# A change to a kernel

A Trainium2 kernel in raw Bass. Each change is traced through the code before it is run; then its result is given, and at the end why.

## The inputs

The reference program's inputs, by name, type and shape:

~~~text
x: float32 [1, 2048, 256]
ctx_1024: float32 [1, 1601, 256]
g_xattn: float32 [1]
g_ffn: float32 [1]
L0_xattn_Wq: float32 [16, 256, 64]
L0_xattn_Wk: float32 [16, 256, 64]
L0_xattn_Wv: float32 [16, 256, 64]
L0_xattn_Wo: float32 [1024, 256]
L0_ffn_w_gate: float32 [768, 256]
L0_ffn_w_up: float32 [768, 256]
L0_ffn_w_down: float32 [256, 768]
~~~

## The kernel

This version passes the check below. Parts that the changes do not touch are left out, as marked.

~~~python
import concourse.bass as bass
from concourse import mybir
from contextlib import ExitStack
import numpy as np
F32 = mybir.dt.float32
F32R = mybir.dt.float32r
I16 = mybir.dt.int16
I32 = mybir.dt.int32
ALU = mybir.AluOpType
ACT = mybir.ActivationFunctionType
AX = mybir.AxisListType
S = 2048
T = 1601
M = 256
H = 16
D = 64
F = 768
BLOCK = 32
P = 128
KT = M // P
FT = F // P
PAIRS = H // 2
CHUNK = 512
CHUNKS = S // CHUNK
TOK = S // P
TT = -(-T // P)
TLAST = T - (TT - 1) * P
TE = T + 1
STEPS = CHUNKS * TT
HALF = 400
MPIECES = [(0, HALF), (HALF, HALF), (2 * HALF, HALF + 2), (TE - HALF - 2, HALF + 2)]
UNITS = (TOK // CHUNKS) * len(MPIECES)
RING = 4
APART = 2 * P
SCALE = float(D) ** -0.5
EPS = 1e-5
ROUND = 1.5 * 2.0 ** 23
QMAX = 2.0 ** 15 - 1
WMAX = 2.0 ** 3 - 1
TINY = 1e-12
SIG = 65536.0
N_TURNED = 24
ACT_TURNED = [0, 2, 4, 6, 8]
DVE_TURNED = [n for n in range(N_TURNED) if n not in ACT_TURNED]
N_WT = 8
N_DN = 3
W_STEPS = 12
WEIGHTS_AT = [i for i in range(1, STEPS) if i % TT not in (2, 9)][:2 * W_STEPS]
TURNED_AT = [36, 37, 38, 39, 48, 49, 50, 51]
LAYERNORM_AT = [36, 37, 40, 44, 48, 50]
ACT_ROUNDS = [0, 1, 3, 4]
X, GATE, UP, GS, OUT = range(5)
OUT3 = ["D3'", "Oa3'", "Ob3'"]
PREP = [f"{k}{n}" for k in "KQV" for n in range(4)]
BEFORE_M = ["K0", "K1", "K2", "K3", "Q0"]
WITHIN_M = {2: "Q1", 6: "V0", 10: "V1", 14: "V2"}
PROLOGUE = BEFORE_M + [WITHIN_M[n] for n in sorted(WITHIN_M)] + ["T0"]
D_AT, OA_AT, OB_AT, T_AT = (2, 14), (6, 18), (8, 20), (9, 21)
PREP_AT = {0: "V3+", 7: "V0", 10: "K0", 12: "K1", 19: "V1", 22: "K2", 24: "K3",
           26: "Q0", 33: "V2", 36: "Q1", 38: "Q2", 48: "Q3"}
FULL = dict(PREP_AT)
for _c in range(CHUNKS):
    _d = "3'" if _c == 0 else str(_c - 1)
    FULL.update({2 * TT * (_c // 2) + _at[_c % 2]: _n for _at, _n in (
        (D_AT, "D" + _d), (OA_AT, "Oa" + _d), (OB_AT, "Ob" + _d), (T_AT, f"T{(_c + 1) % CHUNKS}"))})
assert len(FULL) == 4 * CHUNKS + len(PREP)
FIRST = {i: n for i, n in FULL.items() if n != "Ob3'"}
FIRST.update({D_AT[0]: "Q2+", OA_AT[0]: "Q3+"})
LAST = {i: n for i, n in FULL.items() if n not in PREP + ["T0"]}
LAST.update({i: f"W{n}" for n, i in enumerate(TURNED_AT)})
assert len(LAST) == 4 * CHUNKS + N_WT
TWO_UNITS = [3, 2, 2, 4, 3, 2, 2, 2, 2, 3, 3, 2, 2]
EARLY = sum(TWO_UNITS[-2:])
def desk_order(first=False, last=False):
    return FIRST if first else LAST if last else FULL
def desk_before(p, name):
    def at(order):
        return [order[i] for i in sorted(order)].index(name)
    if isinstance(p, int) and p == -1:
        return PROLOGUE.index(name)
    if isinstance(p, int) and p == 0:
        return len(PROLOGUE) + at(FIRST)
    ahead = len(PROLOGUE) + len(FIRST) - len(FULL)
    if isinstance(p, int) and p == PAIRS:
        return ahead + len(FULL) * (PAIRS - 1) + len(LAST) + OUT3.index(name)
    return p * len(FULL) + (ahead + at(LAST if isinstance(p, int) and p == PAIRS - 1 else FULL))
def prepared(p, name, b):
    return (p, 1 - b) if name.endswith("+") else (p + 1, b)
def units_of_two(d, last=False):
    cycle, n = d // TT, d % TT
    at = EARLY + sum(TWO_UNITS[:n])
    out = [(2 * cycle + 1 + u // UNITS, u % UNITS) for u in range(at, at + TWO_UNITS[n])]
    return [(c, u) for c, u in out if not (last and c >= CHUNKS)]
def quarters_at(d, first=False):
    return [(c, q) for c in range(1 if first else 0, CHUNKS) for q in range(4)
            if TT * (c // 2) + D_AT[c % 2] // 2 + q // 2 == d]
assert sum(TWO_UNITS) == 2 * UNITS
def gated_block(nc, x, ctx, g_xattn, g_ffn, wq, wk, wv, wo, w_gate, w_up, w_down, out):
    whole = ExitStack()
    with whole:
        def sem(name):
            return whole.enter_context(nc.semaphore(name))
        def keep(name, shape, dt=F32):
            return whole.enter_context(nc.sbuf_tensor(name, shape, dt))
# ... lines 105 to 130 left out
        def sb(name, shape, dt=F32):
            return att.enter_context(nc.sbuf_tensor(name, shape, dt))
        def pair_buffers(b):
            q_hi.append(sb(f"q_hi{b}", [P, S], F32R))
            q_lo.append(sb(f"q_lo{b}", [P, S], F32R))
            k_hi.append(sb(f"k_hi{b}", [P, TE], F32R))
            d_hi.append(sb(f"d_hi{b}", [P, TE], F32R))
            d_lo.append(sb(f"d_lo{b}", [P, TE], F32R))
            v_pair.append(sb(f"v_pair{b}", [P, TT, P]))
        q_hi, q_lo, k_hi, d_hi, d_lo, v_pair = [], [], [], [], [], []
        pair_buffers(0)
        xnT = sb("xnT", [P, KT, S])
        ctxT = sb("ctxT", [P, KT, TE])
        pair_buffers(1)
        ctx_nat = [v_pair[b][:, :, :] for b in range(2)]
        k_all = sb("k_all", [P, APART + TE])
        psum_p = sb("psum_p", [P, 2, 2 * CHUNK])
        o_sb = sb("o_sb", [P, 2, CHUNK])
        shift = sb("shift", [P, 2, CHUNK], F32R)
        shift_one = sb("shift_one", [P, P], F32R)
        w_qkv = [sb(f"w_{n}", [P, KT, P]) for n in "qkv"]
        w_o = sb("w_o", [P, M])
        mx = sb("mx", [P, 2, TOK // CHUNKS, len(MPIECES)])
        nm = sb("nm", [P, 2 * TOK // CHUNKS])
        nmT = sb("nmT", [2 * TOK // CHUNKS, P], F32R)
        att.close()
        ffn = ExitStack()
        def sf(name, shape, dt=F32):
            return ffn.enter_context(nc.sbuf_tensor(name, shape, dt))
        def one_after_the_other(first, *then):
            with ExitStack() as scope:
                buffer = scope.enter_context(nc.sbuf_tensor(*first))
# ... lines 163 to 179 left out
        xq_hi = sf("xq_hi", [P, KT, S], F32R)
# ... lines 181 to 185 left out
        sc = [whole.enter_context(nc.psum_tensor(f"scores{b}", [P, 2 * CHUNK], F32)) for b in range(2)]
        mb = whole.enter_context(nc.psum_tensor("mb", [P, 2 * CHUNK], F32))
        ob = whole.enter_context(nc.psum_tensor("ob", [P, CHUNK], F32))
        desk = whole.enter_context(nc.psum_tensor("desk", [P, CHUNK], F32))
        quad = [sc[n // 2][:, (n % 2) * CHUNK:(n % 2 + 1) * CHUNK] for n in range(4)]
# ... lines 191 to 193 left out
        wq_in, wk_in, wv_in = sem("wq_in"), sem("wk_in"), sem("wv_in")
        wo_in, shift_in = sem("wo_in"), sem("shift_in")
        consts, ident0 = sem("consts"), sem("ident0")
        stats, sd_ready, rs_ready, xn_ready = sem("stats"), sem("sd_ready"), sem("rs_ready"), sem("xn_ready")
        tg_ready, table_in = sem("tg_ready"), sem("table_in")
        turned = sem("turned")
        took_act, took_dve = sem("took_act"), sem("took_dve")
        desk_full, desk_free = sem("desk_full"), sem("desk_free")
        hi_ready, zeroed = sem("hi_ready"), sem("zeroed")
        head_zero, k_copied, k_apart, d_ready = sem("head_zero"), sem("k_copied"), sem("k_apart"), sem("d_ready")
        max_full, max_free, nm_ready = sem("max_full"), sem("max_free"), sem("nm_ready")
        sc_full, exp_done, pv_done = sem("sc_full"), sem("exp_done"), sem("pv_done")
        added, den_inv = sem("added"), sem("den_inv")
        o_copied = sem("o_copied")
# ... lines 208 to 226 left out
        def turned_from(n):
            if n < 8:
                kt, c = n // 4, n % 4
                tiles = range(4 * c, min(4 * c + 4, TT))
                return [(ctx_nat[kt][0:key_tile(t), t, :], key_tile(t)) for t in tiles], ctx_in[kt], 32
            if n < 24:
                kt, c = n % 2, n % 8 // 2
                src = [((xn if n < 16 else xn2)[:, 4 * c + j, kt * P:(kt + 1) * P], P) for j in range(4)]
                return (src, xn_ready, 4 * c + 4) if n < 16 else (src, xq_ready[c % 2], c // 2 + 1)
        def weights_from(n):
            if n < 8:
                base, kt, g = n // 4 * FT, n % 4 // 2, n % 2
                return [w_nat[:, base + 3 * g + j, kt * P:(kt + 1) * P] for j in range(3)], W_STEPS * (n // 4 + 1)
            outs = wd_nat[:, :, :].rearrange("p (o a) m -> p o (a m)", o=M // P)
            return [outs[:, o, k * P:(k + 1) * P]
                    for k in (2 * (n - N_WT), 2 * (n - N_WT) + 1) for o in range(M // P)], 3 * W_STEPS
        def turned_to(n):
            kt, c = (n // 4, n % 4) if n < 8 else (n % 2, n % 8 // 2)
            dst = ctxT if n < 8 else xnT if n < 16 else xq_hi
            if n < 8 and c == 3:
                return ctxT[:, kt, c * CHUNK:T], TLAST, ctxT[:, kt, T:TE]
            return dst[:, kt, c * CHUNK:(c + 1) * CHUNK], CHUNK
# ... lines 249 to 255 left out
        def result(j):
            return (quad + [mb[:, 0:CHUNK], mb[:, CHUNK:], ob[:, :], desk[:, :]])[j % 8][:, 0:M]
        def key_tile(t):
            return TLAST if t == TT - 1 else P
        def k_cols(c):
            return c * CHUNK, min(CHUNK, TE - c * CHUNK)
        block = whole.enter_context(nc.Block())
        @block.sync
        def _(sp):
# ... lines 265 to 270 left out
            def load(k, q):
                n = "qkv".index(k)
                for h in range(2):
                    sp.dma_start(w_qkv[n][:, :, h * D:(h + 1) * D], (wq_v, wk_v, wv_v)[n][q, :, :, h, :])\
                      .then_inc((wq_in, wk_in, wv_in)[n], 16)
            def send_shift(p, c):
                sp.wait_ge(desk_free, desk_before(p, f"T{c}") + 1)
                for h in range(2):
                    sp.dma_start(shift[h * D:h * D + 1, c % 2, :].bitcast(F32),
                                 nmT[4 * h:4 * h + 4, :].bitcast(F32)).then_inc(shift_in, 16)
            def window(p, b, first=False, last=False):
                if not last:
                    sp.wait_ge(desk_full, desk_before(p, "V3+") + 1)
                    load("k", p + 1)
                    load("v", p + 1)
                    if first:
                        sp.wait_ge(desk_full, desk_before(p, "Q3+") + 1)
                    load("q", p + 1)
                else:
                    sp.wait_ge(pv_done, p * STEPS)
                    sp.dma_start(w_nat[:, 0:FT, :], w_gate.rearrange("(j p) m -> p j m", p=P)).then_inc(wf_in[0], 16)
                    sp.dma_start(w_nat[:, FT:2 * FT, :], w_up.rearrange("(j p) m -> p j m", p=P)).then_inc(wf_in[1], 16)
                if not first:
                    sp.wait_ge(desk_full, desk_before(p, "Ob3'") + 1)
                    sp.dma_start(w_o[:, :], wo_v[p]).then_inc(wo_in, 16)
                for c in range(1, CHUNKS):
                    send_shift(p, c)
                if not last:
                    send_shift(p, 0)
# ... lines 300 to 305 left out
            sp.dma_start(gates[:, 1:2], g_ffn.unsqueeze(0).broadcast_to([P, 1])).then_inc(g_in, 16)
            sp.dma_start(w_o[:, :], wo_v[0]).then_inc(wo_in, 16)
            sp.wait_ge(zeroed, 4)
            send_shift(-1, 0)
# ... lines 310 to 313 left out
            window(PAIRS - 1, 1, last=True)
            sp.wait_ge(desk_full, desk_before(PAIRS, "Ob3'") + 1)
            sp.dma_start(wd_nat[:, :, :].rearrange("p (o a) m -> p o (a m)", o=M // P),
                         w_down.rearrange("(o p) m -> p o m", p=P)).then_inc(wf_in[2], 16)
# ... lines 318 to 353 left out
            def window(p):
                for i in range(STEPS):
                    add(p, i)
# ... lines 357 to 369 left out
        def _(act):
            def take_turned(n, dst, cols, extra=None):
                act.wait_ge(turned, n + 1)
                last = nc.scalar.activation(dst, quad[n % 4][:, 0:cols], ACT.Copy)
                if extra is not None:
                    last = nc.scalar.activation(extra, quad[n % 4][:, cols - 1:cols], ACT.Copy)
                last.then_inc(took_act, 1)
            def desk_piece(p, name, b):
                k = name[0]
                n = int(name[1]) if k in "QKVT" else 0
                prologue = isinstance(p, int) and p == -1
                bank = prologue_bank(name) if prologue else desk
                if k == "Q":
                    _, to = prepared(p, name, b)
                    c0 = n * CHUNK
                    act.wait_ge(desk_full, desk_before(p, name) + 1)
                    nc.scalar.activation(q_hi[to][:, c0:c0 + CHUNK], bank[:, :], ACT.Copy).then_inc(hi_ready, 1)
                if k == "K":
                    q, to = prepared(p, name, b)
                    c0, w = k_cols(n)
                    copied = k_all[:, APART + c0:APART + c0 + w]
                    act.wait_ge(desk_full, desk_before(p, name) + 1)
                    nc.scalar.activation(copied, bank[:, 0:w], ACT.Copy).then_inc(k_copied, 1)
                    act.wait_ge(k_copied, q * 4 + (n + 1))
                    nc.scalar.activation(k_hi[to][:, c0:c0 + w], copied, ACT.Copy).then_inc(hi_ready, 1)
                if k == "W":
                    dst, w = weights_to(int(name[1:]))
                    act.wait_ge(desk_full, desk_before(p, name) + 1)
                    nc.scalar.activation(dst, desk[:, 0:w], ACT.Copy)\
                       .then_inc(w_split, 1)
                if k == "V":
                    _, to = prepared(p, name, b)
                    act.wait_ge(desk_full, desk_before(p, name) + 1)
                    if n < 3:
                        nc.scalar.activation(v_pair[to][:, 4 * n:4 * n + 4, :],
                                             bank[:, :].rearrange("p (a d) -> p a d", d=P), ACT.Copy)\
                          .then_inc(desk_free, 1)
                    else:
                        nc.scalar.activation(v_pair[to][0:TLAST, TT - 1, :], bank[0:TLAST, 0:P], ACT.Copy)\
                          .then_inc(desk_free, 1)
                if k == "T":
                    act.wait_ge(desk_full, desk_before(p, name) + 1)
                    if not (isinstance(p, int) and p == -1):
                        act.wait_ge(shift_in, p * (32 * CHUNKS) + 32 * (n or CHUNKS))
                    nc.scalar.activation(nmT[:, :], bank[0:2 * TOK // CHUNKS, 0:P], ACT.Copy).then_inc(desk_free, 1)
            act.wait_ge(consts, 1)
            nc.scalar.activation(sd[:, 0:1], epst[:, :], ACT.Sqrt).then_inc(table_in, 1)
            for n in range(0, 8, 2):
                take_turned(n, *turned_to(n))
            for name in PROLOGUE:
                if name == "K2":
                    act.wait_ge(stats, TOK)
                    act.wait_ge(table_in, 1)
                    nc.scalar.activation(sd[:, :], mv[:, :, 1], ACT.Sqrt, bias=epst[:, :]).then_inc(sd_ready, 1)
                    act.wait_ge(g_in, 32)
                    nc.scalar.activation(tg[:, :], gates[:, :], ACT.Tanh).then_inc(tg_ready, 1)
                if name == "Q0":
                    take_turned(8, *turned_to(8))
                desk_piece(-1, name, 0)
            def exp(p, i):
                rows = key_tile(i % TT)
                act.wait_ge(sc_full, p * STEPS + (i + 1))
                if not (isinstance(p, int) and p == 0 and i < RING):
                    act.wait_ge(pv_done, p * STEPS + (i - RING + 1))
                    act.wait_ge(added, p * STEPS + (i - RING + 1))
                nc.scalar.activation(ring[0:rows, i % RING, :], sc[i % 2][0:rows, :], ACT.Exp, scale=SCALE)\
                  .then_inc(exp_done, 1)
            def copy_o(p, c):
                act.wait_ge(pv_done, p * STEPS + TT * (c + 1))
                if c < 2:
                    if not (isinstance(p, int) and p == 0):
                        act.wait_ge(desk_full, desk_before(p - 1, "Ob2") + 1 if c == 0 else desk_before(p, "Ob3'") + 1)
                else:
                    act.wait_ge(desk_full, desk_before(p, f"Ob{c - 2}") + 1)
                nc.scalar.activation(o_sb[:, c % 2, :], ob[:, :], ACT.Copy).then_inc(o_copied, 1)
            def window(p, b, first=False, last=False):
                order = desk_order(first, last)
                for d in range(STEPS // 2):
                    exp(p, 2 * d)
                    exp(p, 2 * d + 1)
                    middle = d and 2 * d % TT == 0
                    if middle:
                        copy_o(p, 2 * d // TT - 1)
                    if 2 * d in order:
                        desk_piece(p, order[2 * d], 1 - b)
                    if (2 * d + 1) % TT == 0:
                        copy_o(p, (2 * d + 1) // TT - 1)
                    if 2 * d + 1 in order:
                        desk_piece(p, order[2 * d + 1], 1 - b)
                copy_o(p, CHUNKS - 1)
# ... lines 460 to 466 left out
            for n in range(16, N_TURNED):
                if n % 4 == 0:
                    c = n % 8 // 2
                    xc = xn2[:, 4 * c:4 * c + 4, :]
                    act.wait_ge(x_cen, 4 * c + 4)
                    nc.scalar.activation(xc, xc, ACT.Copy, bias=ROUND).then_inc(xq_ready[0], 1)
                dst, cols = turned_to(n)
                act.wait_ge(turned, n + 1)
                nc.scalar.activation(dst, quad[n % 4], ACT.Copy, bias=-ROUND).then_inc(x_split, 1)
            def take_product(n):
                dst, m = (gate, n) if n < 4 * FT else (up, n - 4 * FT)
# ... lines 478 to 518 left out
        def _(dve):
            def layernorm_stats(tiles, base):
                for j in tiles:
                    if base == 0 and j % 4 == 0:
                        dve.wait_ge(x_in[j // 4], 16)
                    nc.vector.bn_stats(st[:, j, :], xacc[:, j, :]).then_inc(ln_stats, 1)
                for j in tiles:
                    dve.wait_ge(ln_stats, base + j + 1)
                    nc.vector.bn_aggr(mv[:, j, :], st[:, j, :]).then_inc(stats, 1)
            def take_turned(n, dst, cols, extra=None):
                dve.wait_ge(turned, n + 1)
                last = nc.vector.tensor_copy(dst, quad[n % 4][:, 0:cols])
                if extra is not None:
                    last = nc.vector.tensor_copy(extra, quad[n % 4][:, cols - 1:cols])
                last.then_inc(took_dve, 1)
            def unit_max(g, n, deep):
                bank = mpair[(g * UNITS + n) % 3] if deep else mpair[0]
                j, u = n // 4, n % 4
                if n == 0 and not (isinstance(g, int) and g == 0):
                    dve.wait_ge(nm_ready, g)
                dve.wait_ge(max_full, g * UNITS + (n + 1))
                nc.vector.tensor_reduce(mx[:, :, j, u], bank[:, :, 0:MPIECES[u][1]], AX.X, ALU.max)\
                  .then_inc(max_free, 1)
                if n == UNITS - 1:
                    dve.wait_ge(max_free, g * UNITS + UNITS)
                    nc.vector.tensor_reduce(nm[:, :], mx[:, :, :, :].rearrange("p h j u -> p (h j) u"), AX.X,
                                            ALU.max, negate=True).then_inc(nm_ready, 1)
            def desk_piece(p, name, b):
                k = name[0]
                if k in "QK":
                    q, to = prepared(p, name, b)
                    n = int(name[1])
                    bank = prologue_bank(name) if isinstance(p, int) and p == -1 else desk
                if k == "Q":
                    cols = slice(n * CHUNK, (n + 1) * CHUNK)
                    dve.wait_ge(hi_ready, q * 8 + (PREP.index(name[:2]) + 1))
                    nc.vector.tensor_tensor(q_lo[to][:, cols], bank[:, :], q_hi[to][:, cols].bitcast(F32),
                                            ALU.subtract).then_inc(desk_free, 1)
                if k == "K":
                    c0, w = k_cols(n)
                    if isinstance(p, int) and p == -1 and n == 0:
                        dve.wait_ge(head_zero, 1)
                    dve.wait_ge(k_copied, q * 4 + (n + 1))
                    nc.vector.tensor_tensor(bank[:, 0:w], bank[:, 0:w], k_all[:, c0:c0 + w], ALU.subtract)\
                      .then_inc(k_apart, 1)
                    dve.wait_ge(k_apart, q * 4 + (n + 1))
                    nc.vector.tensor_copy(d_hi[to][:, c0:c0 + w], bank[:, 0:w]).then_inc(d_ready, 1)
                    dve.wait_ge(d_ready, q * 4 + (n + 1))
                    nc.vector.tensor_tensor(d_lo[to][:, c0:c0 + w], bank[:, 0:w],
                                            d_hi[to][:, c0:c0 + w].bitcast(F32), ALU.subtract).then_inc(desk_free, 1)
                if k == "O":
                    c, u = int(name[2]), "ab".index(name[1])
                    dve.wait_ge(desk_full, desk_before(p, name) + 1)
                    dst = xacc[:, 4 * c + 2 * u:4 * c + 2 * u + 2, :]
                    bank = mb[:, u * CHUNK:(u + 1) * CHUNK] if isinstance(p, int) and p == PAIRS else desk[:, :]
                    nc.vector.scalar_tensor_tensor(out=dst, in0=bank.rearrange("p (a m) -> p a m", m=M),
                                                   scalar=tg[:, 0:1], in1=dst, op0=ALU.mult, op1=ALU.add)\
                      .then_inc(desk_free, 1)
                if k == "W":
                    n = int(name[1:])
                    hi, w = weights_to(n)
                    lo = w_lo[:, n // 4, n % 4 // 2, 3 * P * (n % 2):3 * P * (n % 2 + 1)]
                    dve.wait_ge(w_split, n + 1)
                    nc.vector.tensor_tensor(lo, desk[:, 0:w], hi.bitcast(F32), ALU.subtract).then_inc(desk_free, 1)
            def normalise(done, q, p, name):
                cols = slice(q * P, (q + 1) * P)
                if q == 0:
                    dve.wait_ge(desk_full, desk_before(p, name) + 1)
                    dve.wait_ge(o_copied, done + 1)
                nc.vector.reciprocal(desk[:, cols], desk[:, cols]).then_inc(den_inv, 1)
                dve.wait_ge(den_inv, done * 4 + (q + 1))
                o = o_sb[:, int(name[1]) % 2, cols]
                op = nc.vector.tensor_tensor(o, o, desk[:, cols], ALU.mult)
                if q == 3:
                    op.then_inc(desk_free, 1)
                elif isinstance(p, int) and p == PAIRS:
                    op.then_inc(o_norm, 1)
            def quantise_weights(step):
                n, k, half = step // W_STEPS, step % W_STEPS // 2, step % 2
# ... lines 598 to 619 left out
            def second_layernorm(tiles, p, name):
                dve.wait_ge(desk_free, desk_before(p, name) + 1)
                layernorm_stats(tiles, TOK)
                tiles = slice(tiles[0], tiles[-1] + 1)
                nc.vector.tensor_reduce(hi_x[:, tiles], xacc[:, tiles, :], AX.X, ALU.max).then_inc(x_range, 1)
                nc.vector.tensor_reduce(lo_x[:, tiles], xacc[:, tiles, :], AX.X, ALU.min).then_inc(x_range, 1)
            for n in range(1, 8, 2):
                take_turned(n, *turned_to(n))
            layernorm_stats(range(TOK), 0)
            for name in ("K0", "K1"):
                desk_piece(-1, name, 0)
            dve.wait_ge(sd_ready, 1)
            nc.vector.reciprocal(rs[:, :], sd[:, :]).then_inc(rs_ready, 1)
            dve.wait_ge(rs_ready, 1)
            for j in range(TOK):
                nc.vector.tensor_scalar(xn[:, j, :], xacc[:, j, :], mv[:, j, 0:1], rs[:, j:j + 1],
                                        ALU.subtract, ALU.mult).then_inc(xn_ready, 1)
                if j == 7:
                    take_turned(9, *turned_to(9))
            for name in ("K2", "K3"):
                desk_piece(-1, name, 0)
            for n in range(10, 14):
                take_turned(n, *turned_to(n))
            desk_piece(-1, "Q0", 0)
            for n in range(14, 16):
                take_turned(n, *turned_to(n))
            for n in range(UNITS):
                unit_max(0, n, True)
                if WITHIN_M.get(n) == "Q1":
# ... lines 649 to 651 left out
            def window(p, b, first=False, last=False):
                order = desk_order(first, last)
                held = None
                for d in range(STEPS // 2):
                    units, quarters = units_of_two(d, last), quarters_at(d, first)
                    def normalise_one():
                        if quarters:
                            c, q = quarters.pop(0)
                            normalise(p * CHUNKS + (c - 1), q, p, "D3'" if c == 0 else f"D{c - 1}")
                    second = quarters and quarters[0][1] > 0
                    for chunk, n in units[:1]:
                        unit_max(p * CHUNKS + chunk, n, False)
                    if held:
                        desk_piece(*held)
                    if second:
                        normalise_one()
                    for chunk, n in units[1:3]:
                        unit_max(p * CHUNKS + chunk, n, False)
                    if 2 * d in order:
                        desk_piece(p, order[2 * d], 1 - b)
                    normalise_one()
                    for chunk, n in units[3:]:
                        unit_max(p * CHUNKS + chunk, n, False)
                    if not second:
                        normalise_one()
                    held = (p, order[2 * d + 1], 1 - b) if 2 * d + 1 in order else None
                    for i in (2 * d, 2 * d + 1):
                        if last and i in WEIGHTS_AT:
                            quantise_weights(WEIGHTS_AT.index(i))
                        if last and i in LAYERNORM_AT:
                            half = LAYERNORM_AT.index(i)
                            second_layernorm(range(2 * half, 2 * half + 2), p, f"Ob{half // 2}")
                if last:
                    desk_piece(*held)
            dve.wait_ge(tg_ready, 1)
            window(0, 0, first=True)
            with dve.Fori(0, PAIRS // 2 - 1) as n:
# ... lines 689 to 693 left out
            for name in OUT3[1:]:
                desk_piece(PAIRS, name, 0)
                if name[0] == "O":
                    first_tile = TOK - 4 + 2 * "ab".index(name[1])
                    second_layernorm(range(first_tile, first_tile + 2), PAIRS, name)
            def lane_maxima(n, it, src):
                nc.vector.tensor_reduce(lanes[:, n, it:it + 1], src, AX.X, ALU.max,
                                        apply_absolute_value=True).then_inc(lane_max, 1)
            def global_scales(k, n, m):
# ... lines 703 to 707 left out
                nc.vector.scalar_tensor_tensor(out=raw[:, n:m], in0=big[:, n:m], scalar=1.0 / QMAX,
                                               in1=unit[:, n:m], op0=ALU.mult, op1=ALU.mult).then_inc(gm_step, 1)
                dve.wait_ge(gm_step, 5 * k + 2)
                nc.vector.tensor_scalar(sc1[:, n:m, 0], raw[:, n:m], TINY, None, ALU.max).then_inc(gm_step, 1)
# ... lines 712 to 791 left out
            global_scales(4, OUT, OUT + 1)
            nc.vector.tensor_scalar(tgs[:, :], tg[:, 1:2], scb[:, OUT, 0:1], None, ALU.mult).then_inc(gm_unit, 1)
            for it in range(FT):
                g = gate[:, it, :]
                if it in ACT_ROUNDS:
                    dve.wait_ge(o_rnd, ACT_ROUNDS.index(it) + 1)
                else:
                    nc.vector.tensor_scalar(g, g, scb[:, OUT, 1:2], ROUND, ALU.mult, ALU.add).then_inc(o_rnd2, 1)
                    dve.wait_ge(o_rnd2, it + 1 - sum(1 for t in ACT_ROUNDS if t < it))
                nc.vector.tensor_scalar(g, g, ROUND, None, ALU.subtract).then_inc(o_quant, 1)
            dve.wait_ge(gm_unit, 4)
            for j in range(TOK):
                dve.wait_ge(dn_full, j + 1)
                nc.vector.scalar_tensor_tensor(out=xacc[:, j, :], in0=result(j), scalar=tgs[:, :],
                                               in1=xacc[:, j, :], op0=ALU.mult, op1=ALU.add).then_inc(dn_free, 1)
        @block.tensor
        def _(pe):
            def mm(out_, lhsT, rhs, start=True, stop=True, onto=False):
                return nc.tensor.matmul(out_, lhsT, rhs, start=start, stop=stop, skip_group_check=onto)
            def copied_out(n):
                if n in ACT_TURNED:
                    pe.wait_ge(took_act, ACT_TURNED.index(n) + 1)
                else:
                    pe.wait_ge(took_dve, DVE_TURNED.index(n) + 1)
            def turn(n):
                src, ready, value = turned_from(n)
                pe.wait_ge(ready, value)
                if n >= 4:
                    copied_out(n - 4)
                at = 0
                for ap, rows in src:
                    last = nc.tensor.transpose(quad[n % 4][:, at:at + rows], ap, ident[0:rows, 0:rows])
                    at += rows
                last.then_inc(turned, 1)
            def desk_piece(p, name, b):
                k = name[0]
                n = int(name[1:].rstrip("'+")) if k in "QKVTDW" else 0
                bank = prologue_bank(name) if isinstance(p, int) and p == -1 else desk
                if k in "QKV":
                    q, _ = prepared(p, name, b)
                    if n == 0:
                        pe.wait_ge({"Q": wq_in, "K": wk_in, "V": wv_in}[k], q * 32 + 32)
                if k == "W":
                    src, value = weights_from(n)
                    pe.wait_ge(w_step, value)
                if k == "D":
                    done = p * STEPS + (0 if name.endswith("'") else TT * (n + 1))
                    pe.wait_ge(added, done)
                if k == "O":
                    n = int(name[2])
                    if not name.endswith("'"):
                        pe.wait_ge(wo_in, p * 16 + 16)
                if k == "T":
                    pe.wait_ge(nm_ready, p * CHUNKS + ((n or CHUNKS) + 1))
                if k == "W":
                    pe.wait_ge(desk_free, desk_before(p, name))
                    for j, ap in enumerate(src):
                        last = nc.tensor.transpose(desk[:, j * P:(j + 1) * P], ap, ident[:, :])
                elif not (isinstance(p, int) and p == -1):
                    pe.wait_ge(desk_free, desk_before(p, name))
                elif name[0] in "VT":
                    pe.wait_ge(desk_free, desk_before(p, name))
                elif desk_before(p, name) >= 4:
                    pe.wait_ge(desk_free, desk_before(p, name) - 3)
                if k in "QK":
                    src, w = (xnT, w_qkv[0]) if k == "Q" else (ctxT, w_qkv[1])
                    c0, cols = (n * CHUNK, CHUNK) if k == "Q" else k_cols(n)
                    for kt in range(KT):
                        last = mm(bank[:, 0:cols], w[:, kt, :], src[:, kt, c0:c0 + cols], kt == 0, kt == KT - 1)
                if k == "V":
                    for t in range(4 * n, min(4 * n + 4, TT)):
                        rows = key_tile(t)
                        for kt in range(KT):
                            last = mm(bank[0:rows, (t % 4) * P:(t % 4 + 1) * P], ctxT[:, kt, t * P:t * P + rows],
                                      w_qkv[2][:, kt, :], kt == 0, kt == KT - 1)
                if k == "T":
                    last = nc.tensor.transpose(bank[0:2 * TOK // CHUNKS, 0:P], nm[:, :], ident[:, :])
                if k == "D":
                    for h in range(2):
                        last = mm(desk[h * D:(h + 1) * D, :], ones[:, :],
                                  psum_p[:, int(name[1]) % 2, h * CHUNK:(h + 1) * CHUNK])
                if k == "O":
                    for j in range(2):
                        tok = (2 * "ab".index(name[1]) + j) * P
                        last = mm(desk[:, j * M:(j + 1) * M], o_sb[:, n % 2, tok:tok + P], w_o[:, :])
                last.then_inc(desk_full, 1)
            def unit_scores(q, c, n, b, deep):
                bank = mpair[(c * UNITS + n) % 3] if deep else mpair[0]
                j, u = c * 4 + n // 4, n % 4
                if n == 0:
                    pe.wait_ge(hi_ready, q * 8 + (len(BEFORE_M) + c))
                if not deep:
                    pe.wait_ge(max_free, q * (CHUNKS * UNITS) + (c * UNITS + n))
                elif c * UNITS + n >= 3:
                    pe.wait_ge(max_free, c * UNITS + n - 2)
                else:
                    pe.wait_ge(desk_free, 4)
                k0, w = MPIECES[u]
                for h in range(2):
                    own = slice(h * D, (h + 1) * D)
                    last = mm(bank[:, h, 0:w], q_hi[b][own, j * P:(j + 1) * P], k_hi[b][own, k0:k0 + w])
                last.then_inc(max_full, 1)
            def scores(p, i, b):
                c, t = i // TT, i % TT
                rows = key_tile(t)
                if t == 0:
                    pe.wait_ge(shift_in, p * (32 * CHUNKS) + 32 * (c + 1))
                if isinstance(p, int) and p == 0 and i < 2:
                    pe.wait_ge(max_free, UNITS + EARLY)
# ... lines 901 to 1042 left out
_INS = ["x", "ctx_1024", "g_xattn", "g_ffn", "L0_xattn_Wq", "L0_xattn_Wk", "L0_xattn_Wv", "L0_xattn_Wo",
        "L0_ffn_w_gate", "L0_ffn_w_up", "L0_ffn_w_down"]
def kernel(**inputs):
# ... lines 1046 to 1049 left out
    for name in _INS:
        a = np.ascontiguousarray(inputs[name])
        arrays[f"in_{name}"] = a
        args.append(nc.dram_tensor(f"in_{name}", a.shape, mybir.dt.from_np(a.dtype), kind="ExternalInput").ap())
    args.append(nc.dram_tensor("out_0", (1, S, M), F32, kind="ExternalOutput").ap())
# ... lines 1055 to 1058 left out
~~~

## The check

Each version is built for the chip and then run in the instruction-level simulator with its race detector on. The run must end, and the outputs must be finite and agree with the reference within bounds. A version can fail by a data race, a semaphore race, a deadlock, NaN or inf, wrong values, a read of memory that it has not written, or a refusal by the build. The simulator fills memory that was never written with NaN and refuses most reads of bytes that still belong to an earlier tile. The race detector takes semaphore waits and drains, with what follows from them, as order. Queue order serves between TensorE's matmuls and transposes, except in the row-tile case below; on another engine it does not order a compute instruction's write after an earlier compute instruction's read, whatever the distance. It also counts as data races, when nothing orders them, two engines on one PSUM bank and 32-partition quadrant, reads included; two matmuls from different row tiles of one tiling mode into one bank and quadrant; and two Pool instructions in which different Q7 cores both read or both write the same 16 partitions, the cores being counted from each operand's start partition. A wait on an engine's compute instruction covers its earlier compute instructions. Most reads of SBUF or PSUM bytes last written under another tensor's name are refused, padding included.

## Change 1, to the kernel above

~~~diff
--- before.py
+++ after.py
@@ -40,14 +40,12 @@
 TINY = 1e-12
 SIG = 65536.0
 N_TURNED = 24
-ACT_TURNED = [0, 2, 4, 6, 8]
-DVE_TURNED = [n for n in range(N_TURNED) if n not in ACT_TURNED]
 N_WT = 8
 N_DN = 3
 W_STEPS = 12
 WEIGHTS_AT = [i for i in range(1, STEPS) if i % TT not in (2, 9)][:2 * W_STEPS]
-TURNED_AT = [36, 37, 38, 39, 48, 49, 50, 51]
-LAYERNORM_AT = [36, 37, 40, 44, 48, 50]
+TURNED_AT = [28, 30, 34, 35, 42, 43, 46, 47]
+LAYERNORM_AT = [36, 37, 42, 44, 50, 51]
 ACT_ROUNDS = [0, 1, 3, 4]
 X, GATE, UP, GS, OUT = range(5)
 OUT3 = ["D3'", "Oa3'", "Ob3'"]
@@ -55,9 +53,11 @@
 BEFORE_M = ["K0", "K1", "K2", "K3", "Q0"]
 WITHIN_M = {2: "Q1", 6: "V0", 10: "V1", 14: "V2"}
 PROLOGUE = BEFORE_M + [WITHIN_M[n] for n in sorted(WITHIN_M)] + ["T0"]
-D_AT, OA_AT, OB_AT, T_AT = (2, 14), (6, 18), (8, 20), (9, 21)
-PREP_AT = {0: "V3+", 7: "V0", 10: "K0", 12: "K1", 19: "V1", 22: "K2", 24: "K3",
-           26: "Q0", 33: "V2", 36: "Q1", 38: "Q2", 48: "Q3"}
+D_AT, OA_AT, OB_AT, T_AT = (6, 18), (12, 22), (14, 24), (10, 21)
+PREP_AT = {0: "V3+", 2: "K0", 4: "V0", 8: "K1", 16: "K2", 20: "K3",
+           26: "Q0", 28: "Q1", 30: "V1", 34: "V2", 42: "Q2", 46: "Q3"}
+WQ_HIGH_AT, WQ_LOW_AT = 10, 12
+WO_HIGH_AT, WO_LOW_AT = 9, 10
 FULL = dict(PREP_AT)
 for _c in range(CHUNKS):
     _d = "3'" if _c == 0 else str(_c - 1)
@@ -65,11 +65,11 @@
         (D_AT, "D" + _d), (OA_AT, "Oa" + _d), (OB_AT, "Ob" + _d), (T_AT, f"T{(_c + 1) % CHUNKS}"))})
 assert len(FULL) == 4 * CHUNKS + len(PREP)
 FIRST = {i: n for i, n in FULL.items() if n != "Ob3'"}
-FIRST.update({D_AT[0]: "Q2+", OA_AT[0]: "Q3+"})
+FIRST.update({2: "Q2+", 4: "Q3+", D_AT[0]: "K0", OA_AT[0]: "V0"})
 LAST = {i: n for i, n in FULL.items() if n not in PREP + ["T0"]}
 LAST.update({i: f"W{n}" for n, i in enumerate(TURNED_AT)})
 assert len(LAST) == 4 * CHUNKS + N_WT
-TWO_UNITS = [3, 2, 2, 4, 3, 2, 2, 2, 2, 3, 3, 2, 2]
+TWO_UNITS = [3, 2, 2, 3, 2, 3, 3, 3, 2, 2, 3, 2, 2]
 EARLY = sum(TWO_UNITS[-2:])
 def desk_order(first=False, last=False):
     return FIRST if first else LAST if last else FULL
@@ -91,9 +91,11 @@
     at = EARLY + sum(TWO_UNITS[:n])
     out = [(2 * cycle + 1 + u // UNITS, u % UNITS) for u in range(at, at + TWO_UNITS[n])]
     return [(c, u) for c, u in out if not (last and c >= CHUNKS)]
-def quarters_at(d, first=False):
-    return [(c, q) for c in range(1 if first else 0, CHUNKS) for q in range(4)
-            if TT * (c // 2) + D_AT[c % 2] // 2 + q // 2 == d]
+def chunk_ended(d, first, ahead):
+    for c in range(1 if first else 0, CHUNKS):
+        if TT * (c // 2) + D_AT[c % 2] // 2 + ahead == d:
+            return c
+    return None
 assert sum(TWO_UNITS) == 2 * UNITS
 def gated_block(nc, x, ctx, g_xattn, g_ffn, wq, wk, wv, wo, w_gate, w_up, w_down, out):
     whole = ExitStack()
@@ -139,17 +141,25 @@
             v_pair.append(sb(f"v_pair{b}", [P, TT, P]))
         q_hi, q_lo, k_hi, d_hi, d_lo, v_pair = [], [], [], [], [], []
         pair_buffers(0)
-        xnT = sb("xnT", [P, KT, S])
+        xn_hi = sb("xn_hi", [P, KT, S], F32R)
+        xn_lo = sb("xn_lo", [P, KT, S], F32R)
         ctxT = sb("ctxT", [P, KT, TE])
         pair_buffers(1)
         ctx_nat = [v_pair[b][:, :, :] for b in range(2)]
         k_all = sb("k_all", [P, APART + TE])
         psum_p = sb("psum_p", [P, 2, 2 * CHUNK])
         o_sb = sb("o_sb", [P, 2, CHUNK])
+        rden = sb("rden", [P, CHUNK])
+        o_hi = sb("o_hi", [P, CHUNK], F32R)
+        o_lo = sb("o_lo", [P, CHUNK], F32R)
         shift = sb("shift", [P, 2, CHUNK], F32R)
         shift_one = sb("shift_one", [P, P], F32R)
         w_qkv = [sb(f"w_{n}", [P, KT, P]) for n in "qkv"]
+        wq_hi = sb("wq_hi", [P, KT, P], F32R)
+        wq_lo = sb("wq_lo", [P, KT, P], F32R)
         w_o = sb("w_o", [P, M])
+        wo_hi = sb("wo_hi", [P, M], F32R)
+        wo_lo = sb("wo_lo", [P, M], F32R)
         mx = sb("mx", [P, 2, TOK // CHUNKS, len(MPIECES)])
         nm = sb("nm", [P, 2 * TOK // CHUNKS])
         nmT = sb("nmT", [2 * TOK // CHUNKS, P], F32R)
@@ -197,6 +207,8 @@
         stats, sd_ready, rs_ready, xn_ready = sem("stats"), sem("sd_ready"), sem("rs_ready"), sem("xn_ready")
         tg_ready, table_in = sem("tg_ready"), sem("table_in")
         turned = sem("turned")
+        wq_high, wq_low, wo_high, wo_low = sem("wq_high"), sem("wq_low"), sem("wo_high"), sem("wo_low")
+        o_scaled, o_high, o_split = sem("o_scaled"), sem("o_high"), sem("o_split")
         took_act, took_dve = sem("took_act"), sem("took_dve")
         desk_full, desk_free = sem("desk_full"), sem("desk_free")
         hi_ready, zeroed = sem("hi_ready"), sem("zeroed")
@@ -242,7 +254,7 @@
                     for k in (2 * (n - N_WT), 2 * (n - N_WT) + 1) for o in range(M // P)], 3 * W_STEPS
         def turned_to(n):
             kt, c = (n // 4, n % 4) if n < 8 else (n % 2, n % 8 // 2)
-            dst = ctxT if n < 8 else xnT if n < 16 else xq_hi
+            dst = ctxT if n < 8 else xn_hi if n < 16 else xq_hi
             if n < 8 and c == 3:
                 return ctxT[:, kt, c * CHUNK:T], TLAST, ctxT[:, kt, T:TE]
             return dst[:, kt, c * CHUNK:(c + 1) * CHUNK], CHUNK
@@ -412,11 +424,22 @@
                     if not (isinstance(p, int) and p == -1):
                         act.wait_ge(shift_in, p * (32 * CHUNKS) + 32 * (n or CHUNKS))
                     nc.scalar.activation(nmT[:, :], bank[0:2 * TOK // CHUNKS, 0:P], ACT.Copy).then_inc(desk_free, 1)
+            def q_weights_high(q):
+                act.wait_ge(wq_in, q * 32 + 32)
+                nc.scalar.activation(wq_hi[:, :, :], w_qkv[0][:, :, :], ACT.Copy).then_inc(wq_high, 1)
+            def o_weights_high(p):
+                act.wait_ge(wo_in, p * 16 + 16)
+                nc.scalar.activation(wo_hi[:, :], w_o[:, :], ACT.Copy).then_inc(wo_high, 1)
+            def values_high(p, c):
+                act.wait_ge(o_scaled, p * CHUNKS + c)
+                nc.scalar.activation(o_hi[:, :], o_sb[:, (c - 1) % 2, :], ACT.Copy).then_inc(o_high, 1)
             act.wait_ge(consts, 1)
             nc.scalar.activation(sd[:, 0:1], epst[:, :], ACT.Sqrt).then_inc(table_in, 1)
             for n in range(0, 8, 2):
                 take_turned(n, *turned_to(n))
             for name in PROLOGUE:
+                if name == "K1":
+                    q_weights_high(0)
                 if name == "K2":
                     act.wait_ge(stats, TOK)
                     act.wait_ge(table_in, 1)
@@ -424,8 +447,12 @@
                     act.wait_ge(g_in, 32)
                     nc.scalar.activation(tg[:, :], gates[:, :], ACT.Tanh).then_inc(tg_ready, 1)
                 if name == "Q0":
-                    take_turned(8, *turned_to(8))
+                    for n in (8, 9):
+                        take_turned(n, *turned_to(n))
                 desk_piece(-1, name, 0)
+                if name == "Q0":
+                    for n in range(10, 16):
+                        take_turned(n, *turned_to(n))
             def exp(p, i):
                 rows = key_tile(i % TT)
                 act.wait_ge(sc_full, p * STEPS + (i + 1))
@@ -452,6 +479,13 @@
                         copy_o(p, 2 * d // TT - 1)
                     if 2 * d in order:
                         desk_piece(p, order[2 * d], 1 - b)
+                    c = chunk_ended(d, first, 1)
+                    if c is not None:
+                        values_high(p, c)
+                    if d == WO_HIGH_AT:
+                        o_weights_high(p)
+                    if d == WQ_HIGH_AT and not last:
+                        q_weights_high(p + 1)
                     if (2 * d + 1) % TT == 0:
                         copy_o(p, (2 * d + 1) // TT - 1)
                     if 2 * d + 1 in order:
@@ -580,18 +614,39 @@
                     lo = w_lo[:, n // 4, n % 4 // 2, 3 * P * (n % 2):3 * P * (n % 2 + 1)]
                     dve.wait_ge(w_split, n + 1)
                     nc.vector.tensor_tensor(lo, desk[:, 0:w], hi.bitcast(F32), ALU.subtract).then_inc(desk_free, 1)
+            def q_weights_low(q):
+                dve.wait_ge(wq_high, q + 1)
+                nc.vector.tensor_tensor(wq_lo[:, :, :], w_qkv[0][:, :, :], wq_hi[:, :, :].bitcast(F32),
+                                        ALU.subtract).then_inc(wq_low, 1)
+            def o_weights_low(p):
+                dve.wait_ge(wo_high, p + 1)
+                nc.vector.tensor_tensor(wo_lo[:, :], w_o[:, :], wo_hi[:, :].bitcast(F32), ALU.subtract)\
+                  .then_inc(wo_low, 1)
+            def invert(p, c):
+                name = "D3'" if c == 0 else f"D{c - 1}"
+                dve.wait_ge(desk_full, desk_before(p, name) + 1)
+                nc.vector.reciprocal(rden[:, :], desk[:, :]).then_inc(desk_free, 1)
+            def scale_values(p, c):
+                o = o_sb[:, (c - 1) % 2, :]
+                dve.wait_ge(desk_free, desk_before(p, "D3'" if c == 0 else f"D{c - 1}") + 1)
+                dve.wait_ge(o_copied, p * CHUNKS + c)
+                nc.vector.tensor_tensor(o, o, rden[:, :], ALU.mult).then_inc(o_scaled, 1)
+            def values_low(p, c):
+                dve.wait_ge(o_high, p * CHUNKS + c)
+                nc.vector.tensor_tensor(o_lo[:, :], o_sb[:, (c - 1) % 2, :], o_hi[:, :].bitcast(F32), ALU.subtract)\
+                  .then_inc(o_split, 1)
             def normalise(done, q, p, name):
                 cols = slice(q * P, (q + 1) * P)
                 if q == 0:
                     dve.wait_ge(desk_full, desk_before(p, name) + 1)
                     dve.wait_ge(o_copied, done + 1)
                 nc.vector.reciprocal(desk[:, cols], desk[:, cols]).then_inc(den_inv, 1)
-                dve.wait_ge(den_inv, done * 4 + (q + 1))
+                dve.wait_ge(den_inv, q + 1)
                 o = o_sb[:, int(name[1]) % 2, cols]
                 op = nc.vector.tensor_tensor(o, o, desk[:, cols], ALU.mult)
                 if q == 3:
                     op.then_inc(desk_free, 1)
-                elif isinstance(p, int) and p == PAIRS:
+                else:
                     op.then_inc(o_norm, 1)
             def quantise_weights(step):
                 n, k, half = step // W_STEPS, step % W_STEPS // 2, step % 2
@@ -623,11 +678,18 @@
                 tiles = slice(tiles[0], tiles[-1] + 1)
                 nc.vector.tensor_reduce(hi_x[:, tiles], xacc[:, tiles, :], AX.X, ALU.max).then_inc(x_range, 1)
                 nc.vector.tensor_reduce(lo_x[:, tiles], xacc[:, tiles, :], AX.X, ALU.min).then_inc(x_range, 1)
+            def lower_half(n):
+                kt, c = n % 2, n % 8 // 2
+                cols = slice(c * CHUNK, (c + 1) * CHUNK)
+                dve.wait_ge(took_act, n - 3)
+                nc.vector.tensor_tensor(xn_lo[:, kt, cols], quad[n % 4], xn_hi[:, kt, cols].bitcast(F32),
+                                        ALU.subtract).then_inc(took_dve, 1)
             for n in range(1, 8, 2):
                 take_turned(n, *turned_to(n))
             layernorm_stats(range(TOK), 0)
             for name in ("K0", "K1"):
                 desk_piece(-1, name, 0)
+            q_weights_low(0)
             dve.wait_ge(sd_ready, 1)
             nc.vector.reciprocal(rs[:, :], sd[:, :]).then_inc(rs_ready, 1)
             dve.wait_ge(rs_ready, 1)
@@ -635,14 +697,15 @@
                 nc.vector.tensor_scalar(xn[:, j, :], xacc[:, j, :], mv[:, j, 0:1], rs[:, j:j + 1],
                                         ALU.subtract, ALU.mult).then_inc(xn_ready, 1)
                 if j == 7:
-                    take_turned(9, *turned_to(9))
+                    lower_half(8)
+                    lower_half(9)
             for name in ("K2", "K3"):
                 desk_piece(-1, name, 0)
-            for n in range(10, 14):
-                take_turned(n, *turned_to(n))
+            for n in range(10, 12):
+                lower_half(n)
             desk_piece(-1, "Q0", 0)
-            for n in range(14, 16):
-                take_turned(n, *turned_to(n))
+            for n in range(12, 16):
+                lower_half(n)
             for n in range(UNITS):
                 unit_max(0, n, True)
                 if WITHIN_M.get(n) == "Q1":
@@ -653,27 +716,28 @@
                 order = desk_order(first, last)
                 held = None
                 for d in range(STEPS // 2):
-                    units, quarters = units_of_two(d, last), quarters_at(d, first)
-                    def normalise_one():
-                        if quarters:
-                            c, q = quarters.pop(0)
-                            normalise(p * CHUNKS + (c - 1), q, p, "D3'" if c == 0 else f"D{c - 1}")
-                    second = quarters and quarters[0][1] > 0
+                    units = units_of_two(d, last)
                     for chunk, n in units[:1]:
                         unit_max(p * CHUNKS + chunk, n, False)
                     if held:
                         desk_piece(*held)
-                    if second:
-                        normalise_one()
                     for chunk, n in units[1:3]:
                         unit_max(p * CHUNKS + chunk, n, False)
                     if 2 * d in order:
                         desk_piece(p, order[2 * d], 1 - b)
-                    normalise_one()
+                    c = chunk_ended(d, first, 0)
+                    if c is not None:
+                        invert(p, c)
+                        scale_values(p, c)
                     for chunk, n in units[3:]:
                         unit_max(p * CHUNKS + chunk, n, False)
-                    if not second:
-                        normalise_one()
+                    c = chunk_ended(d, first, 1)
+                    if c is not None:
+                        values_low(p, c)
+                    if d == WO_LOW_AT:
+                        o_weights_low(p)
+                    if d == WQ_LOW_AT and not last:
+                        q_weights_low(p + 1)
                     held = (p, order[2 * d + 1], 1 - b) if 2 * d + 1 in order else None
                     for i in (2 * d, 2 * d + 1):
                         if last and i in WEIGHTS_AT:
@@ -681,8 +745,6 @@
                         if last and i in LAYERNORM_AT:
                             half = LAYERNORM_AT.index(i)
                             second_layernorm(range(2 * half, 2 * half + 2), p, f"Ob{half // 2}")
-                if last:
-                    desk_piece(*held)
             dve.wait_ge(tg_ready, 1)
             window(0, 0, first=True)
             with dve.Fori(0, PAIRS // 2 - 1) as n:
@@ -809,10 +871,10 @@
             def mm(out_, lhsT, rhs, start=True, stop=True, onto=False):
                 return nc.tensor.matmul(out_, lhsT, rhs, start=start, stop=stop, skip_group_check=onto)
             def copied_out(n):
-                if n in ACT_TURNED:
-                    pe.wait_ge(took_act, ACT_TURNED.index(n) + 1)
+                if n < 8 and n % 2 == 0:
+                    pe.wait_ge(took_act, n // 2 + 1)
                 else:
-                    pe.wait_ge(took_dve, DVE_TURNED.index(n) + 1)
+                    pe.wait_ge(took_dve, n // 2 + 1 if n < 8 else n - 3)
             def turn(n):
                 src, ready, value = turned_from(n)
                 pe.wait_ge(ready, value)
@@ -830,17 +892,21 @@
                 if k in "QKV":
                     q, _ = prepared(p, name, b)
                     if n == 0:
-                        pe.wait_ge({"Q": wq_in, "K": wk_in, "V": wv_in}[k], q * 32 + 32)
+                        if k == "Q":
+                            pe.wait_ge(wq_low, q + 1)
+                        else:
+                            pe.wait_ge({"K": wk_in, "V": wv_in}[k], q * 32 + 32)
                 if k == "W":
                     src, value = weights_from(n)
                     pe.wait_ge(w_step, value)
                 if k == "D":
-                    done = p * STEPS + (0 if name.endswith("'") else TT * (n + 1))
-                    pe.wait_ge(added, done)
+                    c = 0 if name.endswith("'") else n + 1
+                    pe.wait_ge(added, p * STEPS + TT * c)
                 if k == "O":
                     n = int(name[2])
                     if not name.endswith("'"):
-                        pe.wait_ge(wo_in, p * 16 + 16)
+                        pe.wait_ge(wo_low, p + 1)
+                    pe.wait_ge(o_split, p * CHUNKS + (0 if name.endswith("'") else n + 1))
                 if k == "T":
                     pe.wait_ge(nm_ready, p * CHUNKS + ((n or CHUNKS) + 1))
                 if k == "W":
@@ -853,11 +919,17 @@
                     pe.wait_ge(desk_free, desk_before(p, name))
                 elif desk_before(p, name) >= 4:
                     pe.wait_ge(desk_free, desk_before(p, name) - 3)
-                if k in "QK":
-                    src, w = (xnT, w_qkv[0]) if k == "Q" else (ctxT, w_qkv[1])
-                    c0, cols = (n * CHUNK, CHUNK) if k == "Q" else k_cols(n)
+                if k == "Q":
+                    cols = slice(n * CHUNK, (n + 1) * CHUNK)
+                    terms = [(w, x_, kt) for kt in range(KT)
+                             for w, x_ in ((wq_hi, xn_hi), (wq_lo, xn_hi), (wq_hi, xn_lo))]
+                    for m, (w, x_, kt) in enumerate(terms):
+                        last = mm(bank[:, :], w[:, kt, :], x_[:, kt, cols], m == 0, m == len(terms) - 1)
+                if k == "K":
+                    c0, cols = k_cols(n)
                     for kt in range(KT):
-                        last = mm(bank[:, 0:cols], w[:, kt, :], src[:, kt, c0:c0 + cols], kt == 0, kt == KT - 1)
+                        last = mm(bank[:, 0:cols], w_qkv[1][:, kt, :], ctxT[:, kt, c0:c0 + cols],
+                                  kt == 0, kt == KT - 1)
                 if k == "V":
                     for t in range(4 * n, min(4 * n + 4, TT)):
                         rows = key_tile(t)
@@ -873,7 +945,8 @@
                 if k == "O":
                     for j in range(2):
                         tok = (2 * "ab".index(name[1]) + j) * P
-                        last = mm(desk[:, j * M:(j + 1) * M], o_sb[:, n % 2, tok:tok + P], w_o[:, :])
+                        for m, (o, w) in enumerate(((o_hi, wo_hi), (o_lo, wo_hi), (o_hi, wo_lo))):
+                            last = mm(desk[:, j * M:(j + 1) * M], o[:, tok:tok + P], w[:, :], m == 0, m == 2)
                 last.then_inc(desk_full, 1)
             def unit_scores(q, c, n, b, deep):
                 bank = mpair[(c * UNITS + n) % 3] if deep else mpair[0]
~~~

### Trace

1. Hunks in order:
- Constants: the `ACT_TURNED` lists go; `TURNED_AT`, `LAYERNORM_AT`, `D_AT`, `OA_AT`, `OB_AT`, `T_AT`, `PREP_AT`, `FIRST` and `TWO_UNITS` are renumbered.
- `quarters_at` becomes `chunk_ended`.
- SBUF: `xn_hi`/`xn_lo` replace `xnT`; `rden`, `o_hi`, `o_lo`, `wq_hi`, `wq_lo`, `wo_hi`, `wo_lo` are new.
- Seven new semaphores; `turned_to` targets `xn_hi`.
- ACT: `q_weights_high`, `o_weights_high`, `values_high`; it now takes turned 8 to 15.
- DVE: the low halves, `invert`, `scale_values`, `lower_half`; `normalise` waits on `q + 1`; the final `desk_piece(*held)` goes.
- PE: `copied_out` counts, Q and O as three F32R products, waits on `wq_low`, `wo_low`, `o_split`.
- The sync engine's `window` and `send_shift` have no hunk.

2. Slots. D falls at 6, 18, 32, 44; Oa at 12, 22, 38, 48; Ob at 14, 24, 40, 50; T at 10, 21, 36, 47. PREP takes 0, 2, 4, 8, 16, 20, 26, 28, 30, 34, 42, 46. These are 28 distinct slots, so the assertion holds. LAST adds 28, 30, 34, 35, 42, 43, 46, 47. Slot 47 held T0, which LAST drops. Slot 51 is empty, so `held` is None at the end and the removed call has nothing to do.

3. Units. The sum is 32 and `EARLY` is 4. After d=4 the count is 4+3+2+2+3+2=16, so chunk 1 is complete before T1 at slot 10. After d=10 it is 32, before T2 at 21. In FIRST, Q2+ at 2 and Q3+ at 4 precede chunk 2 (d=5) and chunk 3 (d=11). The `hi_ready` order K0..K3, Q0..Q3 is kept.

4. Turned counts. ACT takes 0, 2, 4, 6 and then 8..15, so `took_act` for n≥8 is n-3, as `lower_half` waits. DVE takes four odd tiles and then 8..15, so `took_dve` is also n-3, as `copied_out` waits. For 16, one more DVE take than before gives 13, which is again n-3. ACT and DVE both read a quad bank, but `dve.wait_ge(took_act, n - 3)` separates them. The PE's wait on `took_dve` covers both.

5. Could the prologue stall? ACT takes 8 and 9 after K2 and K3, which need PE and `stats` but no later DVE piece. DVE reaches `lower_half(8)` after eight `xn` tiles, enough for turn 8. ACT takes 10 after Q0, and turn(14) needs `lower_half(10)`. The PE must therefore issue Q0 before turn(14); its prologue is left out, so this remains unknown. DVE's `q_weights_low(0)` waits for ACT after K0, which has no return dependence.

6. Weight splits. `q_weights_high(p+1)` at d=10 waits on `wq_in`, and low at d=12 waits on `wq_high`. Q0 at slot 26 waits on `wq_low`. The next q load waits for a later `desk_full`, so it follows both reads. Could `wo_hi` be overwritten while Ob3' reads it? `act.wait_ge(wo_in, p * 16 + 16)` is met by a DMA issued after `desk_full` of Ob3', which rules that out.

7. Values. `invert` writes `rden`; `scale_values` waits on that `desk_free` and on `o_copied` 4p+c. `values_high` waits on `o_scaled` 4p+c: windows 0 gives 3, and window 1 with c=0 gives 4, so the counts match. `values_low` waits on `o_high`, and Oa/Ob wait on `o_split`. The next `rden` write follows a DVE wait on `o_high`, which already covers the earlier read. The F32R writers of all new operands are printed, and they are written before they are read. Neither `reciprocal` nor the subtracts take two PSUM inputs, the case in which the Trainium skill on PSUM says the second reads as zeros.

8. Space. The printed attention buffers come to 84528+32768+12816+7432+8192+4096+6144+4096+512+3072+2048+1024+2048+672 = 169448 bytes. Buffers declared with `keep` are left out, so the total cannot be formed. The growth is 26624 bytes.

9. The slots moved, but who else depends on their order? The unchanged sync window reads, for a window that is not first:
`sp.wait_ge(desk_full, desk_before(p, "Ob3'") + 1)`, then the `w_o` DMA, and only then `for c in range(1, CHUNKS): send_shift(p, c)`.
Before, Ob3' was slot 8 and T1 slot 9, so the SP passed Ob3' before T1 existed. Now T1 is slot 10, Oa3' 12 and Ob3' 14.

10. Follow window p=1. The prologue sends one shift (32), and window 0 sends c=1, 2, 3, 0, reaching 160. Scores for step 0 need 128+32=160, which is met. At step 13, c=1 and t=0, and `scores` does `pe.wait_ge(shift_in, p * (32 * CHUNKS) + 32 * (c + 1))` = 192. Only `send_shift(1, 1)` adds those 32. T1 itself completes: PE turns `nm`, ACT copies it into `nmT` and raises `desk_free`. The SP is not there to see it, because it is still waiting on `desk_full` for Ob3'.

11. Can the PE issue Ob3' before scores 13? Ob3' belongs to slot 14, after step 13. The ACT loop treats slots 14 and 15 at d=7, following exp(12) and exp(13); the DVE loop does likewise. The PE loop body is left out, but an escape requires it to run a desk piece ahead of the scores of an earlier step. With `sc[i % 2]` double buffered, scores are normally issued at or ahead of their own step, which makes the gap wider. The PE is one in-order stream, so its blocked wait on 192 holds Ob3' behind it. The cycle is: PE scores 13 waits for the SP's `send_shift(1, 1)`; the SP waits for `desk_full` of Ob3'; Ob3' stands behind scores 13 on the PE.

12. Window 0 escapes, since `if not first` skips the wait. The loss of progress arises at step 13 of the second pair, on any timing, given desk pieces at their slots. No certain fault was found ahead of it: counts, splits and bank reads close in steps 4 to 7, while PE prologue order and total SBUF space stay unseen. Waits that can never be met rank first, so a deadlock is the forecast.

Verdict before the run: it deadlocks (chance of passing: 7 in 100).

### Result

The version deadlocked.

~~~text
DeadlockException: Deadlock detected!
simulate(): machine quiescent with 6 timeline(s) still parked — deadlock:
  Core 0: PE waits for SP, SP waits for PE.
  The program has branches, so an instruction said to be still to come may never run.
  Core 0: PE is stuck at I-5993 (RegisterAlu, just before kernel.py:872): shift_in (Sem111) is 160 and must be >= 192. SP I-134 (DMACopy, kernel.py:291) would add 16, but comes 3 instructions after I-9562, where SP is stuck; 21 more instructions would add to it.
  Core 0: SP is stuck at I-9562 (FusedRegOps, just before kernel.py:307): desk_full (Sem130) is 43 and must be >= 45. PE I-5736 (Matmult, kernel.py:872) adds 1 on each pass of its loop, and PE is stuck in that loop at I-5993; 82 more instructions would add to it.
  Core 0: DVE is stuck at I-3267 (TensorReduce, kernel.py:574): max_full (Sem138) is 100 and must be >= 101. PE I-5697 (Matmult, kernel.py:872) adds 1 on each pass of its loop, and PE is stuck in that loop at I-5993; 171 more instructions would add to it.
  Core 0: ACT is stuck at I-1535 (EventSemaphore, just before kernel.py:462): sc_full (Sem141) is 65 and must be >= 66. PE I-5715 (Matmult, kernel.py:872) adds 1 on each pass of its loop, and PE is stuck in that loop at I-5993; 155 more instructions would add to it.
  Core 0: PL is stuck at I-9568 (FusedRegOps, just before kernel.py:361): exp_done (Sem142) is 65 and must be >= 67. ACT I-1411 (Activation, kernel.py:462) adds 1 on each pass of its loop, and ACT is stuck in that loop at I-1535; 155 more instructions would add to it.
~~~

## Trying a fix

Steps 9 to 11 found this fault. PE's `shift_in` 160 against 192 is scores 13 in pair 1. SP's `desk_full` 43 is 10 + 27 + 6, so T1 is in; 45 is Ob3'. A repair can send shift 1 before that wait.

~~~diff
--- before.py
+++ after.py
@@ -303,8 +303,9 @@
                     sp.dma_start(w_nat[:, 0:FT, :], w_gate.rearrange("(j p) m -> p j m", p=P)).then_inc(wf_in[0], 16)
                     sp.dma_start(w_nat[:, FT:2 * FT, :], w_up.rearrange("(j p) m -> p j m", p=P)).then_inc(wf_in[1], 16)
+                send_shift(p, 1)
                 if not first:
                     sp.wait_ge(desk_full, desk_before(p, "Ob3'") + 1)
                     sp.dma_start(w_o[:, :], wo_v[p]).then_inc(wo_in, 16)
-                for c in range(1, CHUNKS):
+                for c in range(2, CHUNKS):
                     send_shift(p, c)
                 if not last:
~~~

T1 at slot 10 needs nothing from the SP's later waits, so shift 1 arrives before scores 13. Ob3' at 14 then releases the `w_o` load before ACT wants it at d=9, and T2 follows at slot 21. The count of shifts is unchanged, and T1 follows the last reads of that `shift` half. The remaining risk is a fault in the later windows or the feed-forward part that the stall hid; a pass is the likelier end. Chance of passing: 82 in 100.

The patched version passed the check.

The run confirms the cure: with shift 1 sent above the wait, the check ends without a deadlock and with right values; the patched version was not run on a chip. No hidden fault showed in the later windows or the feed-forward part. The patch adds no real order, since the PE issues Ob3' only after T1's `desk_free`, and it gives up no part of the change. Moving Ob3' back ahead of scores 13 in the PE's stream would be another place, untried; slot 12 would not do, since the message shows slot 12 behind scores 13.

## Why change 1 failed

Two in-order streams must not each wait for what the other has still to issue; the rule is in the code and the message. Before the change, Ob3' at slot 8 came ahead of T1 at slot 9 and of chunk 1, so the same SP lines were harmless. A chip would hang too (not run): the Trainium skill on debugging hangs lists an unsatisfiable set of semaphore waits as a cause.

The trace in hindsight. Steps 9 to 11 decided it: the moved slots against the unchanged SP window.

One side remark in step 11 is inexact: ACT treats slots 14 and 15 "at d=7, following exp(12) and exp(13)". The loop calls `exp(p, 2 * d)` and `exp(p, 2 * d + 1)` first, so at d=7 these are exp(14) and exp(15). "The DVE loop does likewise" is false: that loop runs no `exp`, and it keeps slot 2d+1 in `held` until the next d, so a piece at slot 15 would fall at d=8. The conclusion rests on the order of the PE and the SP, so it stands.

Step 11 also rested on the left-out PE `window`, with "normally issued at or ahead of their own step" a guess. The message supports it: the count of `desk_full` shows that even Oa3' at slot 12 was behind scores 13.

The first run reached pair 1 and the patched version passed, which settles the doubts of steps 5 and 8 on prologue order and on space.

To carry over. When pieces move to other slots in one engine's schedule, check each unchanged stream that waits on them in a fixed order: here, whether an awaited piece now falls behind a step that needs what that stream sends after the wait.
